# A change to a kernel

A Trainium2 kernel in raw Bass. Each change is traced through the code before it is run; then its result is given, and at the end why.

## The inputs

From the reference program:

~~~python
kernel_name = 'mk_gnn_resnorm_d1_gnn_r64_a62aba'
_drawn_inputs = setup_inputs
def setup_inputs(seed: int=0):
    np.random.seed(seed)
    _w = jnp.asarray
    def _rec_inputs():
        import jax
        import jax.numpy as jnp
        _gk = jax.random.key(seed)
        x = -0.0003713 + 1 * jax.random.normal(jax.random.fold_in(_gk, 1), (100000, 128), jnp.float32)
        src = jax.random.randint(jax.random.fold_in(_gk, 2), (50000,), 0, 100000, jnp.int32)
        dst = jnp.minimum((100000 * jax.random.uniform(jax.random.fold_in(_gk, 3), (50000,)) ** 2.0).astype(jnp.int32), 99999)
        _o = jnp.argsort(dst, stable=True)
        src = src[_o]
        dst = dst[_o]
        edge_attr_64 = 0.000155561 + 1.00019 * jax.random.normal(jax.random.fold_in(_gk, 11), (50000, 64), jnp.float32)
        return (x, src, dst, edge_attr_64)
    x, src, dst, edge_attr_64 = _rec_inputs()
    def _L0_gnn_setup():
        import jax, jax.numpy as jnp
        import numpy as np
        N, E, D, ED = (100000, 9375, 128, 64)
        RMS_EPS = 1.1920929e-07
        DEG_POWER = 0.5
        key = jax.random.key(seed)
        ks = jax.random.split(key, 12)
        s = 0.05
        return {'x': jax.random.normal(ks[0], (N, D), jnp.float32), 'edge_index': jax.random.randint(ks[1], (2, E), 0, N, jnp.int32), 'edge_attr': jax.random.normal(ks[2], (E, ED), jnp.float32), 'W1n': jax.random.normal(ks[3], (D, D), jnp.float32) * s, 'b1n': jnp.zeros((D,), jnp.float32), 'W2n': jax.random.normal(ks[4], (D, D), jnp.float32) * s, 'b2n': jnp.zeros((D,), jnp.float32), 'W1e': jax.random.normal(ks[5], (ED, D), jnp.float32) * s, 'b1e': jnp.zeros((D,), jnp.float32), 'W2e': jax.random.normal(ks[6], (D, D), jnp.float32) * s, 'b2e': jnp.zeros((D,), jnp.float32), 'gin_eps': jnp.float32(0.0), 'rms_w': jnp.ones((D,), jnp.float32)}
    _L0_gnn_all = _L0_gnn_setup()
    _L0_gnn_in = {k: v for k, v in _L0_gnn_all.items() if k in ('W1n', 'b1n', 'W2n', 'b2n', 'W1e', 'b1e', 'W2e', 'b2e', 'gin_eps', 'rms_w')}
    del _L0_gnn_all
    return {'x': x, 'src': src, 'dst': dst, 'edge_attr_64': edge_attr_64, 'L0_gnn_W1n': _L0_gnn_in['W1n'], 'L0_gnn_b1n': _L0_gnn_in['b1n'], 'L0_gnn_W2n': _L0_gnn_in['W2n'], 'L0_gnn_b2n': _L0_gnn_in['b2n'], 'L0_gnn_W1e': _L0_gnn_in['W1e'], 'L0_gnn_b1e': _L0_gnn_in['b1e'], 'L0_gnn_W2e': _L0_gnn_in['W2e'], 'L0_gnn_b2e': _L0_gnn_in['b2e'], 'L0_gnn_gin_eps': _L0_gnn_in['gin_eps'], 'L0_gnn_rms_w': _L0_gnn_in['rms_w']}
def setup_inputs(seed=0):
    import zlib
    import numpy as np
    out = dict(_drawn_inputs(seed))
    spreads = {'L0_gnn_b1n': (0.0, 0.413),
     'L0_gnn_b2n': (0.0, 0.1),
     'L0_gnn_b1e': (0.0, 2.0),
     'L0_gnn_b2e': (0.0, 2.0),
     'L0_gnn_rms_w': (1.0, 0.2)}
    factors = {'edge_attr_64': 6.833, 'L0_gnn_W1e': 6.826, 'L0_gnn_W2e': 5.415}
    for name, (base, spread) in spreads.items():
        noise = np.random.default_rng([zlib.crc32(name.encode()), seed]).standard_normal(out[name].shape)
        drawn = base * np.exp(spread * noise) if base else spread * noise
        out[name] = jnp.asarray(drawn.astype(out[name].dtype))
    for name, factor in factors.items():
        out[name] = (out[name] * factor).astype(out[name].dtype)
    return out
~~~

## The kernel

This version passes the check below. Parts that the changes do not touch are left out, as marked.

~~~python
import concourse.bass as bass
from concourse import mybir
from contextlib import ExitStack
class Count:
    def __init__(self, i, per, base, first=1, last=2):
        self.i, self.per, self.base, self.first, self.last = i, per, base, first, last
    def __add__(self, k):
        return Count(self.i, self.per, self.base + k, self.first, self.last)
    def __sub__(self, k):
        return Count(self.i, self.per, self.base - k, self.first, self.last)
    def __mul__(self, k):
        return Count(self.i, self.per * k, self.base * k, self.first, self.last)
    def __floordiv__(self, k):
        assert self.per % k == 0
        return Count(self.i, self.per // k, self.base // k, self.first, self.last)
    def below(self, limit):
        lo, hi = self.per * self.first + self.base, self.per * (self.last - 1) + self.base
        assert hi < limit or lo >= limit
        return hi < limit
    def value(self):
        return self.i * self.per + self.base if self.base >= 0 else self.i * self.per - -self.base
def build(nc, x, src, dst, edge_attr, W1n, b1n, W2n, b2n, W1e, b1e, W2e, b2e, gin_eps, rms_w, out):
    f32 = mybir.dt.float32
    bf16 = mybir.dt.bfloat16
    f16 = mybir.dt.float16
    i32 = mybir.dt.int32
    ALU = mybir.AluOpType
    ACT = mybir.ActivationFunctionType
    P = 128
    N, D = x.shape
    E, ED = edge_attr.shape
    RMS_EPS = 1.1920929e-07
    EPS_FLOOR = 1e-12
    LN_EPS = 1e-05
    TB = 4
    W = TB * P
    G = 7
    T = -(-E // (P * G * 2 * TB)) * G * 2 * TB
    TG = T // G
    SEG = P * TG
    BATCHES = T // TB
    GB = TG // TB
    PAIRS = BATCHES // 2
    REST = E - (G - 1) * SEG
    FULL_P, LAST_T = REST // TG, REST % TG
    assert 0 < FULL_P < P and 0 < LAST_T and TG % TB == 0 and BATCHES % 2 == 0
    NO_NODE = 2 * N
    XS = 34
    ER = 4
    SUMP = 4
    SPILL_LAG = 7
    CHUNK = 14
    STAGES = 3
    CHUNKS = T // CHUNK
    assert TG % CHUNK == 0 and T % CHUNK == 0
    DR = 4
    JOIN_STEP = 5
    JOIN_AT = 8
    ROWS = FULL_P // 32 * 32
    SKIP = 1000000.0
    BIG = 65536.0
    LOW = 2 * P
    HIGH = -(-N // LOW)
    HIGH += HIGH % 2
    CS = 4
    LISTS_AT, TURN_AT, JOINS_AT, OPS = 3, 36, 42, 2
    CHUNK_BITS = 2
    KCH = 1 << CHUNK_BITS
    KEYS = KCH * P
    HIGHS = -(-N // KEYS)
    DIGIT = 2048
    CANDS = -(-E // DIGIT)
    COLS = HIGHS + CANDS
    assert COLS <= W // 2 and 2 * HIGH <= HIGHS * KCH and HIGH <= W and DIGIT * CANDS < 65504
    assert E < 65504 and (N + P) * 2 < 2 ** 24
    NPP = N // P
    NREM = N - NPP * P
    BN = 16
    SPB = BN // TB
    BROWS = BN * P
    BLOCKS = -(-N // BROWS)
    LASTC = (N - (BLOCKS - 1) * BROWS) // P
    assert 0 < LASTC < BN and NREM
    STEPS = SPB * BLOCKS
    XR, AR = 4, 4
    RR, ZR = 4, 16
    OUT_LAG = 6
    OR = 4
    SPLIT = BLOCKS - 4
    ALONE = 128
    assert ALONE % (SPB * XR) == 0 and ALONE <= SPLIT * SPB
    agg_d = nc.dram_tensor("agg_scratch", (N + P, D), f32)
    agg_rows = agg_d[:, :]
    key_d = nc.dram_tensor("src_key_scratch", (T * P,), f16)
    spill_d = nc.dram_tensor("sums_scratch", (P, T, D), f32)
    with ExitStack() as ctx:
        def sb(name, shape, dt=f32):
            return ctx.enter_context(nc.sbuf_tensor(name, shape, dt))
        def sem(name):
            return ctx.enter_context(nc.semaphore(name))
        def sems(name, n):
            return [sem(f"{name}{i}") for i in range(n)]
        ident = sb("ident", [P, P])
        iota_i = sb("iota_i", [P, HIGH], i32)
        iota_h = sb("iota_h", [P, HIGH], f16)
        key_i = sb("key_i", [P, KCH], i32)
        key_no = sb("key_no", [P, KCH])
        iota_x = sb("iota_x", [P, COLS], f16)
        ones_b = sb("ones_b", [P, P], bf16)
        w1e = sb("w1e", [ED, D])
        w2e = sb("w2e", [D, D])
        w1n = sb("w1n", [D, D])
        w2n = sb("w2n", [D, D])
        b1e_c = sb("b1e_c", [D, 1])
        b1n_c = sb("b1n_c", [D, 1])
        rms_b = sb("rms_b", [P, D])
        eps1 = sb("eps1", [P, 1])
        eps_abs = sb("eps_abs", [P, 1])
        eps_sign = sb("eps_sign", [P, 1])
        eps_inv = sb("eps_inv", [P, 1])
        rms_eps = sb("rms_eps", [P, 1])
        ln_eps = sb("ln_eps", [P, 1])
        bias_r = sb("bias_r", [3, 2, D])
        bias_p = sb("bias_p", [3, 3, 2, D], bf16)
        bias = sb("bias", [P, 2, TB, D], bf16)
# ... lines 126 to 131 left out
        def sb(name, shape, dt=f32):
            return counting.enter_context(nc.sbuf_tensor(name, shape, dt))
# ... lines 134 to 139 left out
        def sb(name, shape, dt=f32):
            return listing.enter_context(nc.sbuf_tensor(name, shape, dt))
# ... lines 142 to 144 left out
        def sb(name, shape, dt=f32):
            return ctx.enter_context(nc.sbuf_tensor(name, shape, dt))
        staged = sb("staged", [P, STAGES, CHUNK, D])
        persistent, early = ctx, ctx.enter_context(ExitStack())
        def sb(name, shape, dt=f32):
            return early.enter_context(nc.sbuf_tensor(name, shape, dt))
# ... lines 151 to 171 left out
        tops_f = sb("tops_f", [1, G - 1])
        src_x = sb("src_x", [P, T], i32)
        src_top = sb("src_top", [P, T])
        cont = sb("cont", [P, T])
        length = sb("length", [P, T])
        deg = sb("deg", [P, DR, TB])
        root = sb("root", [P, 2, TB])
        ds = sb("ds", [P, 2, TB])
        digits = sb("digits", [P, KCH, COLS], f16)
        ea = sb("ea", [P, ER, 2 * TB, ED])
        highq = sb("highq", [P, ER, 2 * W], f16)
        stepping = early.enter_context(ExitStack())
        def sb(name, shape, dt=f32):
            return stepping.enter_context(nc.sbuf_tensor(name, shape, dt))
        steps = sb("steps", [P, CS, TB, LOW], f16)
        stepping.close()
        def sb(name, shape, dt=f32):
            return early.enter_context(nc.sbuf_tensor(name, shape, dt))
        picks = sb("picks", [P, 2, KCH, W], f16)
        summing = early.enter_context(ExitStack())
        def sb(name, shape, dt=f32):
            return summing.enter_context(nc.sbuf_tensor(name, shape, dt))
# ... lines 194 to 208 left out
        cand_len_i = sb("cand_len_i", [P, CANDS], i32)
        cand_low_i = sb("cand_low_i", [P, CANDS], i32)
        summing.close()
        def sb(name, shape, dt=f32):
            return early.enter_context(nc.sbuf_tensor(name, shape, dt))
        sums = sb("sums", [P, SUMP, 2 * TB, D])
        picked = sb("picked", [P, TB, COLS], f16)
        weights = sb("weights", [P, 2, TB, D])
        eaT = sb("eaT", [ED, 2, W])
        he = sb("he", [P, 2, W])
        msg = sb("msg", [P, 2, TB, D])
        early.close()
        def sb(name, shape, dt=f32):
            return persistent.enter_context(nc.sbuf_tensor(name, shape, dt))
        xn = sb("xn", [P, XR, BN, D])
# ... lines 224 to 244 left out
        ps = [ctx.enter_context(nc.psum_tensor(f"bank{i}", [P, 512], f32)) for i in range(8)]
# ... lines 246 to 288 left out
        first_picked = sem("first_picked")
        deg_picked = sem("deg_picked")
        deg_floored = sem("deg_floored")
        deg_ready = sem("deg_ready")
        root_ready = sem("root_ready")
        ds_ready = sem("ds_ready")
        eaT_done = sem("eaT_done")
        eaT_ready = sem("eaT_ready")
        h_done = sem("h_done")
        h_ready = sem("h_ready")
        m_done = sem("m_done")
        msg_ready = sem("msg_ready")
        weighed = sem("weighed")
# ... lines 302 to 340 left out
        def at(n):
            return n.value() if isinstance(n, Count) else n
        def need(eng, s, value):
            if isinstance(value, Count):
                assert value.per * value.first + value.base > 0
            if not (isinstance(value, int) and value <= 0):
                eng.wait_ge(s, at(value))
        def apart(eng, passed):
            eng.sem_inc(passed, 1)
        def run(eng, total, unroll, step, tail=0, peel=0):
            rounds = total // unroll - peel
            for n in range(unroll):
                step(n, n % unroll)
            with eng.Fori(1, rounds) as i:
                for u in range(unroll):
                    step(Count(i, unroll, u, 1, rounds), u)
            for n in range(rounds * unroll, total + tail):
                step(n, n % unroll)
# ... lines 359 to 361 left out
            def written(lo, hi):
                for n in range(lo, hi):
                    step(n, n % unroll)
            def looped(lo, hi):
                with eng.Fori(lo, hi) as i:
                    for u in range(unroll):
                        step(Count(i, unroll, u, lo, hi), u)
# ... lines 369 to 376 left out
        def solo(m):
            return m < ALONE if isinstance(m, int) else m.below(ALONE)
        def live(n, total):
            return not isinstance(n, int) or 0 <= n < total
        def late(B):
            return isinstance(B, int) and B >= BLOCKS - 2
        def scaled_steps(n, u, lag, near):
            if not isinstance(n, int) or n < STEPS + 4:
                return [(n - lag, u - lag)] if live(n - lag, STEPS) else []
            def reached(i):
                return min(STEPS + 4 - lag + 2 * (i - STEPS - 4), i - near)
            return [(m, m) for m in range(reached(n), min(reached(n + 1), STEPS))]
        def block_loads(B, ring):
            return (B // ring + 1 + (isinstance(B, int) and B == BLOCKS - 1)) * 16
        def ag_landed(B, slot):
            return block_loads(B, AR) - 16 * (slot == 0)
        def place(n, u):
            return n // SPB, (u // SPB) % XR, (u // SPB) % AR, (u % SPB) * TB
        ZERO_FIRST, ZERO_THEN = 8, 20
        ZERO_AHEAD = len(agg_zeroed)
        ZERO_TILES = -(-NPP // BN)
        ZERO_DMAS = ZERO_TILES + 2
        WEIGHTS = 8
        COUNTS = ((0, 1), (6, 7))
        def count_bank(b, j):
            return ps[COUNTS[b % 2][j // 2]][:, j % 2 * (W // 2):j % 2 * (W // 2) + COLS]
        DST_DMAS = G + 2
        ROW_BANKS = ((2, 3), (4, 5), (6, 7))
        def pair_rows(q):
            return max(0, min(2 * TB, LAST_T - q * 2 * TB)) if q * 2 < GB else 0
        def ea_dmas(q):
            return 1 if q * 2 >= GB else 3 if pair_rows(q) else 2
        def ea_loaded(b):
            q = b // 2
            return 16 * sum(ea_dmas(k) for k in range(q % ER, q + 1, ER))
        ag_zero = agg_d[0:NPP * P, :].rearrange("(p i) d -> p i d", p=P)
        def block_rows(t, B):
            lo, w = (N - BROWS * (B + 1), BN) if B < BLOCKS - 1 else (NREM, LASTC)
            return t[lo:lo + w * P, :].rearrange("(p i) d -> p i d", p=P)
        def store_step(eng, B, o, k):
            c, w = k * TB, min(TB, LASTC - k * TB)
            eng.wait_ge(fin_dve, SPB + k + 1)
            eng.wait_ge(fin_last, B * SPB + min(k + 1, SPB - 1))
            eng.dma_start(block_rows(out, B)[:, c:c + w, :], on[:, o, c:c + w, :]).then_inc(out_sent[o], 16)
        @block.sync
        def _(sp):
            def src_rows(lo, hi, s, n, landed):
                sp.dma_start(src_x[lo:hi, s * TG:s * TG + n],
                             bass.AP(src.tensor, (G - 1 - s) * SEG + lo * TG, [[TG, hi - lo], [1, n]])).then_inc(landed, 16)
# ... lines 426 to 432 left out
            def zero(first, last):
                for k in range(first, min(last, ZERO_TILES)):
                    c, w = k * BN, min(BN, NPP - k * BN)
                    need(sp, agg_zeroed[k % ZERO_AHEAD], 16 * (k // ZERO_AHEAD))
                    sp.dma_start(ag_zero[:, c:c + w, :], zeros[:, 0:w, :]).then_inc(agg_zeroed[k % ZERO_AHEAD], 16)
            zero(0, 2)
            for o, i in ((w1e[:, :], W1e), (w2e[:, :], W2e), (w1n[:, :], W1n), (w2n[:, :], W2n),
                         (b1e_c[:, :], b1e.rearrange("(p o) -> p o", o=1)),
                         (b1n_c[:, :], b1n.rearrange("(p o) -> p o", o=1)),
                         (rms_b[:, :], rms_w.rearrange("(o d) -> o d", o=1).partition_broadcast(P)),
                         (eps1[:, :], gin_eps.rearrange("(o d) -> o d", o=1).partition_broadcast(P))):
                sp.dma_start(o, i).then_inc(wts_in, 16)
            sp.dma_start(tops_i[:, :], bass.AP(dst.tensor, SEG - 1, [[SEG, 1], [SEG, G - 1]]),
                         allow_slow_non_contiguous=True).then_inc(tops_in, 16)
            sp.dma_start(cand_i[:, :], bass.AP(dst.tensor, 0, [[0, P], [DIGIT, CANDS]]),
                         allow_slow_non_contiguous=True).then_inc(cand_in, 16)
            for k, b2 in ((0, b2e), (1, b2n)):
                sp.dma_start(bias_r[:, k, :], b2.rearrange("(o d) -> o d", o=1).partition_broadcast(3)).then_inc(bias_in, 16)
# ... lines 451 to 454 left out
            def row_loads(q):
                need(sp, picks_ready, (q - ER + 1) * 2)
                sp.dma_start(highq[:, q % ER, :],
                             key_d[q * 2 * W:(q + 1) * 2 * W].rearrange("(o c) -> o c", o=1).partition_broadcast(P)
                             ).then_inc(highq_in[q % ER], 16)
            def edge_loads(q):
                s, first, v = q * 2 // GB, q * 2 * TB % TG, pair_rows(q)
                def rows(lo, hi, n):
                    sp.dma_start(ea[lo:hi, q % ER, 0:n, :].rearrange("p t d -> p (t d)"),
                                 bass.AP(edge_attr.tensor, ((G - 1 - s) * SEG + lo * TG + first) * ED,
                                         [[TG * ED, hi - lo], [1, n * ED]])).then_inc(ea_in[q % ER], 16)
                need(sp, eaT_done, (q - ER + 1) * 2)
                if s > 0:
# ... lines 468 to 473 left out
            def spill(q):
                sp.wait_ge(summed, (q + 1) * 2 * TB)
                need(sp, spilled[q % 2], 16 * (q // 2))
                sp.dma_start(spill_d[:, q * 2 * TB:(q + 1) * 2 * TB, :], sums[:, q % SUMP, :, :]).then_inc(spilled[q % 2], 16)
# ... lines 478 to 490 left out
            def load_block(tile, slot, whole, B, landed):
                if B == BLOCKS - 1:
                    sp.dma_start(tile[:, slot, 0:LASTC, :], block_rows(whole, B)).then_inc(landed, 16)
                    sp.dma_start(tile[0:NREM, slot, LASTC, :], whole[0:NREM, :]).then_inc(landed, 16)
                else:
                    sp.dma_start(tile[:, slot, :, :], block_rows(whole, B)).then_inc(landed, 16)
# ... lines 497 to 502 left out
            def wait_for_groups(B):
                groups = sp.value_load(thr_i[0:1, B:B + 1], min_val=16, max_val=16 * G)
                sp.wait_ge(group_done, groups)
# ... lines 506 to 535 left out
        def _(pool):
# ... lines 537 to 555 left out
            COUNT_LEAD = 16
            def gather(t):
                b, j = t // TB, t % TB
                if j == 0 and b < XS:
                    need(pool, counted, min(BATCHES, t - COUNT_LEAD))
                if j == 0 and b >= XS:
                    pool.wait_ge(msg_ready, b - XS + 1)
                if t == TG:
                    pool.wait_ge(src_rest, 16 * (G - 1))
                pool.indirect_dma_start(out=xs[:, b % XS, j, :], out_offset=None, in_=x,
                                        in_offset=bass.IndirectOffsetOnAxis(ap=src_x[:, t:t + 1], axis=0)
                                        ).then_inc(xs_in[b % XS], 16)
            def chunk_scatters(k):
                return 16 * sum(CHUNK - (c % (TG // CHUNK) == TG // CHUNK - 1) for c in range(k % STAGES, k + 1, STAGES))
            def reload(k):
                if k >= CHUNKS:
                    return
                for q in range(max(0, ((k + 1) * CHUNK - 1) // (2 * TB) - 1), ((k + 1) * CHUNK - 1) // (2 * TB) + 1):
                    pool.wait_ge(spilled[q % 2], 16 * (q // 2 + 1))
                if k >= STAGES:
                    pool.wait_ge(scattered[k % STAGES], chunk_scatters(k - STAGES))
                pool.dma_start(staged[:, k % STAGES, :, :], spill_d[:, k * CHUNK:(k + 1) * CHUNK, :]
                               ).then_inc(reloaded[k % STAGES], 16)
            def scatter(t):
                k, j = t // CHUNK, t % CHUNK
                if j == 0:
                    pool.wait_ge(reloaded[k % STAGES], 16 * (k // STAGES + 1))
                if j == CHUNK // 2:
                    reload(k + STAGES - 1)
                if t % TG == TG - 1:
                    return
                pool.indirect_dma_start(out=agg_rows,
                                        out_offset=bass.IndirectOffsetOnAxis(ap=sca_i[:, t:t + 1], axis=0),
                                        in_=staged[:, k % STAGES, j, :], in_offset=None,
                                        bounds_check=N - 1, oob_is_err=False).then_inc(scattered[k % STAGES], 16)
            def join(s):
                last = (s + 1) * TG // CHUNK - 1
                pool.wait_ge(joined_ready, s + 1)
                for k in range(last - STAGES + 2, last + 1):
                    pool.wait_ge(scattered[k % STAGES], chunk_scatters(k))
                if s == G - 1:
                    pool.wait_ge(scattered[(last - STAGES + 1) % STAGES], chunk_scatters(last - STAGES + 1))
                need(pool, group_done, 16 * s)
                pool.indirect_dma_start(out=agg_rows, out_offset=bass.IndirectOffsetOnAxis(ap=fin_i[:, s:s + 1], axis=0),
                                        in_=joined[:, s, :], in_offset=None, bounds_check=N + P - 1,
                                        oob_is_err=True, compute_op=ALU.add).then_inc(group_done, 16)
            def scatter_on(t):
                if t >= TG and t % TG == JOIN_AT:
                    join(t // TG - 1)
                scatter(t)
# ... lines 606 to 651 left out
        def _(act):
            def dst_rows(lo, hi, s, first, n):
                act.dma_start(dst_x[lo:hi, s, first:first + n],
                              bass.AP(dst.tensor, (G - 1 - s) * SEG + lo * TG + first - 1, [[TG, hi - lo], [1, n]])
                              ).then_inc(dst_in, 16)
# ... lines 657 to 663 left out
            act.wait_ge(consts, 4)
            act.activation(iota_h[:, :], iota_i[:, :], ACT.Copy).then_inc(iota_set, 1)
            act.wait_ge(src_parts, 1)
            act.activation(src_key[:, :], src_key_i[:, :], ACT.Copy).then_inc(src_cols, 1)
            act.activation(src_top[:, :], src_top_i[:, :], ACT.Copy).then_inc(src_cols, 1)
            act.wait_ge(high_turned, 1)
            act.activation(high_b[:, :], ps[2][0:BATCHES, :], ACT.Copy).then_inc(high_ready, 1)
            act.wait_ge(dst_in, DST_DMAS * 16)
            act.activation(dst_f[:, :, :], dst_x[:, :, :], ACT.Copy).then_inc(dst_set, 1)
            act.wait_ge(dst_cols, 1)
            act.wait_ge(iota_set, 1)
            def count_step(b, u):
                s = u % CS
                need(act, counted, b - CS + 1)
                for j in range(TB - 1):
                    act.activation(steps[:, s, j, :], iota_h[:, 0:LOW], ACT.Sign,
                                   bias=dst_step[:, bass.ds(at(b * TB + j), 1)]).then_inc(steps_ready, 1)
            run(act, BATCHES, CS, count_step)
            def take_inputs(b, u):
                act.wait_ge(eaT_done, at(b + 1))
                need(act, h_done, b - 1)
                act.activation(eaT[:, u % 2, :], ps[2][0:ED, :], ACT.Copy).then_inc(eaT_ready, 1)
            def edge_step(b):
                m, r = b - 3, (b - 3) % 2
                if 0 <= m < BATCHES:
                    act.wait_ge(root_ready, m + 1)
                    need(act, weighed, m - 1)
                    act.activation(ds[:, r, :], root[:, r, :], ACT.Copy, scale=eps_inv[:, 0:1]).then_inc(ds_ready, 1)
                if b < BATCHES:
                    act.wait_ge(h_done, b + 1)
                    need(act, m_done, b - 1)
                    act.activation(he[:, b % 2, :], ps[3][:, :], ACT.Relu, bias=b1e_c[:, 0:1]).then_inc(h_ready, 1)
                if 0 <= m < BATCHES:
                    act.wait_ge(msg_ready, m + 1)
                    act.wait_ge(ds_ready, m + 1)
                    need(act, summed, (m - 1) * TB)
                    for j in range(TB):
                        last = act.activation(weights[:, r, j, :], msg[:, r, j, :], ACT.Copy,
                                              scale=ds[:, r, j:j + 1])
                    last.then_inc(weighed, 1)
                if b + 1 < BATCHES:
                    take_inputs(b + 1, b + 1)
                m, r = b - 2, (b - 2) % 2
                if 0 <= m < BATCHES:
                    act.wait_ge(deg_ready, m + 1)
                    need(act, ds_ready, m - 1)
                    act.activation(root[:, r, :], deg[:, m % DR, :], ACT.Sqrt).then_inc(root_ready, 1)
                if b >= GB + JOIN_STEP and (b - JOIN_STEP) % GB == 0:
                    s = (b - JOIN_STEP) // GB - 1
                    act.wait_ge(tails_summed, s + 1)
                    act.activation(joined[:, s, :], ps[3][:, 0:D], ACT.Copy).then_inc(joined_ready, 1)
            act.wait_ge(eps_ready, 1)
            act.wait_ge(wts_in, 16 * WEIGHTS)
            take_inputs(0, 0)
            for b in range(BATCHES + JOIN_STEP + 1):
                edge_step(b)
            def root_variance(k, c):
                act.wait_ge(variance_ready, at(k + 1))
                need(act, rstd_ready, k - 1)
                act.activation(spread[:, c % 2, :], variance[:, c % 2, :], ACT.Sqrt, bias=ln_eps[:, 0:1],
                               scale=1.0 / D).then_inc(spread_ready, 1)
            def node_step(n, u):
                m, v, s = n - 6, (u - 6) % ZR, (u - 6) % 4
                if live(m, STEPS):
                    act.wait_ge(ssq_ready, at(m + 1))
                    need(act, z_ready, m - 3)
                    act.activation(rms[:, s, :], ssq[:, v // SPB, s * TB:s * TB + TB], ACT.Sqrt, bias=rms_eps[:, 0:1],
                                   scale=1.0 / D).then_inc(rms_ready, 1)
                m, s = n - 2, (u - 2) % 2
                if live(m, STEPS):
                    act.wait_ge(cT_done, at(m + 1))
                    need(act, hn_done, m - 1)
                    act.activation(cT[:, s, :], ps[s][:, :], ACT.Copy).then_inc(cT_ready, 1)
                m, s = n - 3, (u - 3) % 2
                if live(m, STEPS):
                    act.wait_ge(hn_done, at(m + 1))
                    need(act, o_done, m - 1)
                    act.activation(hn[:, s, :], ps[2 + s][:, :], ACT.Relu, bias=b1n_c[:, 0:1]).then_inc(hn_ready, 1)
                k, c = (n - 16) // SPB, ((u - 16) // SPB) % 4
                if u % SPB == 0 and live(k, BLOCKS) and not late(k):
# ... lines 744 to 772 left out
        def _(dve):
            done = [0]
            def link(ins):
                done[0] += 1
                ins.then_inc(dchain, 1)
                dve.wait_ge(dchain, done[0])
            dve.memset(dst_x[:, :, :], NO_NODE).then_inc(dst_padded, 1)
            dve.memset(zeros[:, :, :], 0.0).then_inc(zero_set, 1)
            dve.memset(ea[ROWS:P, :, :, :], 0.0).then_inc(ea_padded, 1)
            dve.memset(rms_eps[:, :], RMS_EPS)
            link(dve.memset(ln_eps[:, :], LN_EPS * RMS_EPS))
            def by_group(tile):
                return tile[:, :].rearrange("p (g t) -> p g t", t=TG)
# ... lines 786 to 874 left out
            def turned(k):
                for first, n in ((0, TB), (TB, G - TB)):
                    yield (slice(first, first + n),
                           ps[ROW_BANKS[k][first // TB]][:, 0:n * P].rearrange("p (g q) -> p g q", q=P))
            def make_joins():
# ... lines 880 to 956 left out
                yield
                dve.wait_ge(wts_in, 16 * WEIGHTS)
                link(dve.tensor_scalar(eps1[:, :], eps1[:, :], 1.0, None, ALU.add))
                yield
# ... lines 961 to 969 left out
                yield
                dve.reciprocal(eps_inv[:, :], eps1[:, :]).then_inc(eps_ready, 1)
                yield
            lists, joins = make_lists(), make_joins()
# ... lines 974 to 1003 left out
            def pick_column(b, c):
                return dve.tensor_scalar(picks[:, b % 2, c, :], highq[:, b // 2 % ER, b % 2 * W:(b % 2 + 1) * W], key_no[:, c:c + 1], None, ALU.is_equal)
            def pick_columns(b):
                dve.wait_ge(highq_in[0], 16)
                for c in range(KCH):
                    last = pick_column(b, c)
                last.then_inc(picks_ready, 1)
# ... lines 1011 to 1020 left out
            link(dve.tensor_scalar(digit_i[:, :, :], cnt_i[:, :, :], DIGIT - 1, None, ALU.bitwise_and))
            for half in range(2):
                dve.tensor_copy(digits[:, :, 0:HIGHS].rearrange("p (a f) h -> p f a h", f=2)[:, half, :, :],
                                digit_i[:, half, :].rearrange("p (h a) -> p a h", a=2))
            for c in range(KCH):
                last = dve.scalar_tensor_tensor(digits[:, c, HIGHS:COLS], cand_key[:, :], key_no[:, c:c + 1], cand_len[:, :],
                                                ALU.is_equal, ALU.mult)
            last.then_inc(digits_ready, 1)
            dve.memset(sums[:, SUMP - 1, 2 * TB - 1, :], 0.0)
            def degree(b, j):
                if j == 0:
                    dve.wait_ge(first_counted, b + 1)
                    need(dve, root_ready, b - DR + 1)
                if j == TB // 2:
                    dve.wait_ge(second_counted, b + 1)
                return dve.scalar_tensor_tensor(picked[:, j, :], iota_x[:, :], src_top[:, b * TB + j:b * TB + j + 1],
                                                count_bank(b, j), ALU.is_equal, ALU.mult,
                                                accum_out=deg[:, b % DR, j:j + 1])
            def floor_degrees(b):
                dve.wait_ge(deg_picked, b + 1)
                dve.scalar_tensor_tensor(deg[:, b % DR, :], deg[:, b % DR, :], 1.0, length[:, b * TB:(b + 1) * TB],
                                         ALU.max, ALU.mult).then_inc(deg_floored, 1)
            def invert_degrees(b):
                dve.wait_ge(deg_floored, b + 1)
                dve.reciprocal(deg[:, b % DR, :], deg[:, b % DR, :]).then_inc(deg_ready, 1)
            def sum_tile(b, j):
                t, q, k = b * TB + j, b // 2 % SUMP, b % 2 * TB + j
                if j == 0:
                    dve.wait_ge(weighed, b + 1)
                if k == 0 and b // 2 >= SUMP:
                    dve.wait_ge(spilled[b // 2 % 2], 16 * ((b // 2 - SUMP) // 2 + 1))
                    if b // 2 * 2 - 2 * SUMP + 2 in range(GB, BATCHES, GB):
                        dve.wait_ge(tails_summed, (b // 2 * 2 - 2 * SUMP + 2) // GB)
                need(dve, summed, t)
                dve.scalar_tensor_tensor(sums[:, q, k, :], sums[:, (q - (k == 0)) % SUMP, (k - 1) % (2 * TB), :],
                                         cont[:, t:t + 1], weights[:, b % 2, j, :],
                                         ALU.mult, ALU.add).then_inc(summed, 1)
            def messages(b):
                s = b % 2
                dve.wait_ge(xs_in[b % XS], (b // XS + 1) * 16 * TB)
                dve.wait_ge(m_done, b + 1)
                need(dve, weighed, b - 1)
                dve.tensor_tensor(msg[:, s, :, :].rearrange("p j d -> p (j d)"), ps[4 + s][:, :],
                                  xs[:, b % XS, :, :].rearrange("p j d -> p (j d)"), ALU.add).then_inc(msg_ready, 1)
            for b in range(BATCHES + 4):
                picking, found, mixed, adding = b + 1 < BATCHES, 0 <= b - 1 < BATCHES, 0 <= b - 2 < BATCHES, b >= 4
                if picking:
                    dve.wait_ge(highq_in[(b + 1) // 2 % ER], ((b + 1) // (2 * ER) + 1) * 16)
                    need(dve, second_counted, b)
                for c in range(3 + TB):
# ... lines 1071 to 1073 left out
                            column.then_inc(picks_ready, 1)
                    if found:
                        if c == 0:
                            degree(b - 1, 2)
                        if c == 1:
                            degree(b - 1, 3).then_inc(deg_picked, 1)
                        if c == 2:
                            floor_degrees(b - 1)
                        if c == 3:
                            invert_degrees(b - 1)
                    if b < BATCHES:
                        if c == 4:
                            degree(b, 0)
                        if c == 5:
                            degree(b, 1).then_inc(first_picked, 1)
                    if adding and 2 <= c < 2 + TB and (b - 4) * TB + c - 2 < T:
                        sum_tile(b - 4, c - 2)
# ... lines 1091 to 1095 left out
            def invert_spread(k, c):
                dve.wait_ge(spread_ready, at(k + 1))
                need(dve, fin_last, (k - 3) * SPB)
                dve.reciprocal(rstd[:, c, :], spread[:, c % 2, :]).then_inc(rstd_ready, 1)
            def set_offset(k, c):
                dve.wait_ge(rstd_ready, at(k + 1))
                dve.tensor_tensor(offset[:, c, :], neg_mean[:, c, :], rstd[:, c, :], ALU.mult
                                  ).then_inc(offset_ready, 1)
            def part_means(k, c):
                dve.wait_ge(parts_ready, at(k + 1))
                dve.scalar_tensor_tensor(between[:, c % 2, :], apart2[:, c % 2, :], 32.0, apart2[:, c % 2, :],
                                         ALU.mult, ALU.mult).then_inc(between_ready, 1)
                need(dve, fin_ready, (k - 3) * SPB)
                dve.tensor_scalar(neg_mean[:, c, :], mean2[:, c % 2, :], -0.5, None, ALU.mult
                                  ).then_inc(mean_ready, 1)
            def sum_parts(k, c):
                dve.wait_ge(between_ready, at(k + 1))
                dve.tensor_tensor(total[:, c % 2, :], between[:, c % 2, :], within[:, c % 2, :], ALU.add
                                  ).then_inc(total_ready, 1)
            def set_variance(k, c):
                dve.wait_ge(total_ready, at(k + 1))
                need(dve, spread_ready, k - 1)
                dve.scalar_tensor_tensor(variance[:, c % 2, :], ssq[:, c, :], LN_EPS, total[:, c % 2, :],
                                         ALU.mult, ALU.add).then_inc(variance_ready, 1)
            def chain(n, u, lag, phase, of_late, operation):
                k, c = (n - lag) // SPB, ((u - lag) // SPB) % 4
                if u % SPB == phase and live(k, BLOCKS) and late(k) == of_late:
                    operation(k, c)
# ... lines 1124 to 1209 left out
        def _(pe):
# ... lines 1211 to 1216 left out
            def count_step(b):
                s = b % CS
                for j in range(TB):
                    pe.wait_ge(high_hot, b * TB + j + 1)
                    pe.wait_ge(steps_ready, b * (TB - 1) + min(j + 1, TB - 1))
                    first, end = b == 0 and j == 0, b == BATCHES - 1 and j == TB - 1
                    for half in range(2):
                        last = pe.matmul(ps[half][:, 0:HIGH], steps[:, s, j, half * P:(half + 1) * P], oh_hi[:, s, j, :],
                                         start=first, stop=end)
                last.then_inc(counted, 1)
            def turn_rows():
                pe.wait_ge(high_ready, 1)
                pe.wait_ge(ends_ready, 1)
                for k in range(3):
                    for s in range(G):
                        last = pe.transpose(ps[ROW_BANKS[k][s // TB]][:, s % TB * P:(s % TB + 1) * P], rows_b[:, k, s, :],
                                            ident[:, :])
                last.then_inc(ends_turned, 1)
# ... lines 1235 to 1238 left out
            pe.wait_ge(cand_found, 1)
            pe.matmul(ps[2][:, 0:CANDS], ones_f[:, :], cand_own[:, :], start=True, stop=True).then_inc(cand_summed, 1)
            pe.wait_ge(cnt_ready, 1)
            pe.matmul(ps[4][:, 0:HIGH], change[:, :], cnt[:, 0, :], start=True, stop=False)
            pe.matmul(ps[4][:, 0:HIGH], corner[:, 0, :], cnt[:, 1, :], start=False, stop=True)
            pe.matmul(ps[5][:, 0:HIGH], change[:, :], cnt[:, 1, :], start=True, stop=False)
            pe.matmul(ps[5][:, 0:HIGH], corner[:, 1, :], cnt[:, 0, :], start=False, stop=True).then_inc(cnt_turned, 1)
            pe.wait_ge(wts_in, 16 * WEIGHTS)
            def pick_counts(b, s, half):
                pe.wait_ge(picks_ready, b + 1)
                need(pe, deg_picked if half else first_picked, b - 1)
                for tile in range(half * TB // 2, (half + 1) * TB // 2):
                    for c in range(KCH):
                        last = pe.matmul(count_bank(b, tile), picks[:, s, c, tile * P:(tile + 1) * P], digits[:, c, :],
                                         start=c == 0, stop=c == KCH - 1)
                last.then_inc(second_counted if half else first_counted, 1)
            def turn_inputs(b, u):
                pe.wait_ge(ea_in[b // 2 % ER], ea_loaded(b))
                for j in range(TB):
                    last = pe.transpose(ps[2][0:ED, j * P:(j + 1) * P], ea[:, b // 2 % ER, b % 2 * TB + j, :],
                                        ident[:, :])
                last.then_inc(eaT_done, 1)
            def edge_step(b, u):
                s, r = u % 2, (u - 1) % 2
                if live(b, BATCHES):
                    pe.wait_ge(eaT_ready, at(b + 1))
                    need(pe, h_ready, b)
                    need(pe, joined_ready, (b - 1 - JOIN_STEP) // GB)
                    pe.matmul(ps[3][:, :], w1e[:, :], eaT[:, s, :], start=True, stop=True).then_inc(h_done, 1)
                if live(b + 1, BATCHES):
                    turn_inputs(b + 1, u + 1)
                if live(b, BATCHES):
                    pick_counts(b, s, 0)
                if live(b - 1, BATCHES):
                    need(pe, msg_ready, b - 2)
                    pe.matmul(ps[4 + r][:, :], ones_b[:, :], bias[:, 0, :, :].rearrange("p j d -> p (j d)"),
                              start=True, stop=False)
                    pe.wait_ge(h_ready, at(b))
                    for j in range(TB):
                        last = pe.matmul(ps[4 + r][:, j * P:(j + 1) * P], he[:, r, j * P:(j + 1) * P], w2e[:, :],
                                         start=False, stop=j == TB - 1)
                    last.then_inc(m_done, 1)
                if b >= GB + JOIN_STEP and (b - JOIN_STEP) % GB == 0:
                    join_tails((b - JOIN_STEP) // GB - 1, b)
                if live(b, BATCHES):
                    pick_counts(b, s, 1)
            def join_tails(s, b):
                q, k = ((s + 1) * TG - 1) // (2 * TB) % SUMP, ((s + 1) * TG - 1) % (2 * TB)
                pe.wait_ge(summed, (s + 1) * TG)
                pe.wait_ge(h_ready, min(b + 1, BATCHES))
                pe.matmul(ps[3][:, 0:D], same[:, s, :], sums[:, q, k, :], start=True, stop=True
                          ).then_inc(tails_summed, 1)
# ... lines 1291 to 1297 left out
            pe.wait_ge(msg_ready, BATCHES)
            pe.wait_ge(deg_picked, BATCHES)
            pe.wait_ge(joined_ready, G)
            def node_step(n, u):
# ... lines 1302 to 1328 left out
                if live(m, STEPS):
                    pe.wait_ge(cT_ready, at(m + 1))
                    need(pe, hn_ready, m - 1)
                    pe.matmul(ps[2 + s][:, :], w1n[:, :], cT[:, s, :], start=True, stop=True).then_inc(hn_done, 1)
            run_nodes(pe, node_step, 4)
_INS = ['x', 'src', 'dst', 'edge_attr_64', 'L0_gnn_W1n', 'L0_gnn_b1n', 'L0_gnn_W2n', 'L0_gnn_b2n', 'L0_gnn_W1e',
        'L0_gnn_b1e', 'L0_gnn_W2e', 'L0_gnn_b2e', 'L0_gnn_gin_eps', 'L0_gnn_rms_w']
def kernel(**inputs):
# ... lines 1337 to 1342 left out
    for name in _INS:
# ... lines 1344 to 1346 left out
        args.append(nc.dram_tensor(f"in_{name}", a.shape, _mybir.dt.from_np(a.dtype), kind="ExternalInput").ap())
    out = nc.dram_tensor("out_0", arrays["in_x"].shape, _mybir.dt.float32, kind="ExternalOutput").ap()
# ... lines 1349 to 1352 left out
~~~

## The check

Each version is built for the chip and then run in the instruction-level simulator with its race detector on. The run must end, and the outputs must be finite and agree with the reference within bounds. A version can fail by a data race, a semaphore race, a deadlock, NaN or inf, wrong values, a read of memory that it has not written, or a refusal by the build. The simulator fills memory that was never written with NaN and refuses most reads of bytes that still belong to an earlier tile.

## Change 1, to the kernel above

~~~diff
--- before.py
+++ after.py
@@ -107,7 +107,7 @@
         key_no = sb("key_no", [P, KCH])
         iota_x = sb("iota_x", [P, COLS], f16)
         ones_b = sb("ones_b", [P, P], bf16)
-        w1e = sb("w1e", [ED, D])
+        w1e = sb("w1e", [2 * ED, D])
         w2e = sb("w2e", [D, D])
         w1n = sb("w1n", [D, D])
         w2n = sb("w2n", [D, D])
@@ -175,8 +175,8 @@
         cont = sb("cont", [P, T])
         length = sb("length", [P, T])
         deg = sb("deg", [P, DR, TB])
-        root = sb("root", [P, 2, TB])
-        ds = sb("ds", [P, 2, TB])
+        root = sb("root", [P, 2 * TB])
+        ds = sb("ds", [P, 2, 2 * TB])
         digits = sb("digits", [P, KCH, COLS], f16)
         ea = sb("ea", [P, ER, 2 * TB, ED])
         highq = sb("highq", [P, ER, 2 * W], f16)
@@ -212,9 +212,9 @@
         def sb(name, shape, dt=f32):
             return early.enter_context(nc.sbuf_tensor(name, shape, dt))
         sums = sb("sums", [P, SUMP, 2 * TB, D])
-        picked = sb("picked", [P, TB, COLS], f16)
+        picked = sb("picked", [P, 2, TB, COLS], f16)
         weights = sb("weights", [P, 2, TB, D])
-        eaT = sb("eaT", [ED, 2, W])
+        eaT = sb("eaT", [2 * ED, 2, W // 2])
         he = sb("he", [P, 2, W])
         msg = sb("msg", [P, 2, TB, D])
         early.close()
@@ -396,12 +396,14 @@
         ZERO_AHEAD = len(agg_zeroed)
         ZERO_TILES = -(-NPP // BN)
         ZERO_DMAS = ZERO_TILES + 2
-        WEIGHTS = 8
+        WEIGHTS = 9
         COUNTS = ((0, 1), (6, 7))
         def count_bank(b, j):
             return ps[COUNTS[b % 2][j // 2]][:, j % 2 * (W // 2):j % 2 * (W // 2) + COLS]
         DST_DMAS = G + 2
         ROW_BANKS = ((2, 3), (4, 5), (6, 7))
+        def h_bank(f):
+            return ps[2][:, W // 2:W] if f else ps[3][:, 0:W // 2]
         def pair_rows(q):
             return max(0, min(2 * TB, LAST_T - q * 2 * TB)) if q * 2 < GB else 0
         def ea_dmas(q):
@@ -436,7 +438,7 @@
                     need(sp, agg_zeroed[k % ZERO_AHEAD], 16 * (k // ZERO_AHEAD))
                     sp.dma_start(ag_zero[:, c:c + w, :], zeros[:, 0:w, :]).then_inc(agg_zeroed[k % ZERO_AHEAD], 16)
             zero(0, 2)
-            for o, i in ((w1e[:, :], W1e), (w2e[:, :], W2e), (w1n[:, :], W1n), (w2n[:, :], W2n),
+            for o, i in ((w1e[0:ED, :], W1e), (w1e[ED:2 * ED, :], W1e), (w2e[:, :], W2e), (w1n[:, :], W1n), (w2n[:, :], W2n),
                          (b1e_c[:, :], b1e.rearrange("(p o) -> p o", o=1)),
                          (b1n_c[:, :], b1n.rearrange("(p o) -> p o", o=1)),
                          (rms_b[:, :], rms_w.rearrange("(o d) -> o d", o=1).partition_broadcast(P)),
@@ -682,32 +684,35 @@
             def take_inputs(b, u):
                 act.wait_ge(eaT_done, at(b + 1))
                 need(act, h_done, b - 1)
-                act.activation(eaT[:, u % 2, :], ps[2][0:ED, :], ACT.Copy).then_inc(eaT_ready, 1)
+                act.activation(eaT[:, u % 2, :], ps[2][:, 0:W // 2], ACT.Copy).then_inc(eaT_ready, 1)
             def edge_step(b):
                 m, r = b - 3, (b - 3) % 2
-                if 0 <= m < BATCHES:
-                    act.wait_ge(root_ready, m + 1)
-                    need(act, weighed, m - 1)
-                    act.activation(ds[:, r, :], root[:, r, :], ACT.Copy, scale=eps_inv[:, 0:1]).then_inc(ds_ready, 1)
                 if b < BATCHES:
                     act.wait_ge(h_done, b + 1)
                     need(act, m_done, b - 1)
-                    act.activation(he[:, b % 2, :], ps[3][:, :], ACT.Relu, bias=b1e_c[:, 0:1]).then_inc(h_ready, 1)
+                    for f in range(2):
+                        last = act.activation(he[:, b % 2, :].rearrange("p (a f e) -> p f a e", f=2, e=P)[:, f, :, :],
+                                              h_bank(f).rearrange("p (a e) -> p a e", e=P), ACT.Relu, bias=b1e_c[:, 0:1])
+                    last.then_inc(h_ready, 1)
+                if 0 <= m < BATCHES and r == 0:
+                    q = m // 2
+                    act.wait_ge(deg_ready, q + 1)
+                    need(act, ds_ready, q)
+                    act.activation(root[:, :], deg[:, m % DR:m % DR + 2, :].rearrange("p b j -> p (b j)"), ACT.Sqrt
+                                   ).then_inc(root_ready, 1)
+                    act.wait_ge(root_ready, q + 1)
+                    need(act, weighed, m - 2)
+                    act.activation(ds[:, q % 2, :], root[:, :], ACT.Copy, scale=eps_inv[:, 0:1]).then_inc(ds_ready, 1)
                 if 0 <= m < BATCHES:
                     act.wait_ge(msg_ready, m + 1)
-                    act.wait_ge(ds_ready, m + 1)
+                    act.wait_ge(ds_ready, m // 2 + 1)
                     need(act, summed, (m - 1) * TB)
                     for j in range(TB):
                         last = act.activation(weights[:, r, j, :], msg[:, r, j, :], ACT.Copy,
-                                              scale=ds[:, r, j:j + 1])
+                                              scale=ds[:, m // 2 % 2, r * TB + j:r * TB + j + 1])
                     last.then_inc(weighed, 1)
                 if b + 1 < BATCHES:
                     take_inputs(b + 1, b + 1)
-                m, r = b - 2, (b - 2) % 2
-                if 0 <= m < BATCHES:
-                    act.wait_ge(deg_ready, m + 1)
-                    need(act, ds_ready, m - 1)
-                    act.activation(root[:, r, :], deg[:, m % DR, :], ACT.Sqrt).then_inc(root_ready, 1)
                 if b >= GB + JOIN_STEP and (b - JOIN_STEP) % GB == 0:
                     s = (b - JOIN_STEP) // GB - 1
                     act.wait_ge(tails_summed, s + 1)
@@ -1030,19 +1035,21 @@
             def degree(b, j):
                 if j == 0:
                     dve.wait_ge(first_counted, b + 1)
-                    need(dve, root_ready, b - DR + 1)
+                    need(dve, root_ready, (b - DR) // 2 + 1)
                 if j == TB // 2:
                     dve.wait_ge(second_counted, b + 1)
-                return dve.scalar_tensor_tensor(picked[:, j, :], iota_x[:, :], src_top[:, b * TB + j:b * TB + j + 1],
+                return dve.scalar_tensor_tensor(picked[:, b % 2, j, :], iota_x[:, :], src_top[:, b * TB + j:b * TB + j + 1],
                                                 count_bank(b, j), ALU.is_equal, ALU.mult,
                                                 accum_out=deg[:, b % DR, j:j + 1])
+            def pair_degrees(b):
+                return deg[:, (b - 1) % DR:(b - 1) % DR + 2, :].rearrange("p b j -> p (b j)")
             def floor_degrees(b):
                 dve.wait_ge(deg_picked, b + 1)
-                dve.scalar_tensor_tensor(deg[:, b % DR, :], deg[:, b % DR, :], 1.0, length[:, b * TB:(b + 1) * TB],
+                dve.scalar_tensor_tensor(pair_degrees(b), pair_degrees(b), 1.0, length[:, (b - 1) * TB:(b + 1) * TB],
                                          ALU.max, ALU.mult).then_inc(deg_floored, 1)
             def invert_degrees(b):
-                dve.wait_ge(deg_floored, b + 1)
-                dve.reciprocal(deg[:, b % DR, :], deg[:, b % DR, :]).then_inc(deg_ready, 1)
+                dve.wait_ge(deg_floored, b // 2 + 1)
+                dve.reciprocal(pair_degrees(b), pair_degrees(b)).then_inc(deg_ready, 1)
             def sum_tile(b, j):
                 t, q, k = b * TB + j, b // 2 % SUMP, b % 2 * TB + j
                 if j == 0:
@@ -1077,9 +1084,9 @@
                             degree(b - 1, 2)
                         if c == 1:
                             degree(b - 1, 3).then_inc(deg_picked, 1)
-                        if c == 2:
+                        if c == 2 and b % 2 == 0:
                             floor_degrees(b - 1)
-                        if c == 3:
+                        if c == 3 and b % 2 == 0:
                             invert_degrees(b - 1)
                     if b < BATCHES:
                         if c == 4:
@@ -1254,8 +1261,9 @@
                 last.then_inc(second_counted if half else first_counted, 1)
             def turn_inputs(b, u):
                 pe.wait_ge(ea_in[b // 2 % ER], ea_loaded(b))
-                for j in range(TB):
-                    last = pe.transpose(ps[2][0:ED, j * P:(j + 1) * P], ea[:, b // 2 % ER, b % 2 * TB + j, :],
+                for j in range(0, TB, 2):
+                    last = pe.transpose(ps[2][:, j // 2 * P:(j // 2 + 1) * P],
+                                        ea[:, b // 2 % ER, b % 2 * TB + j:b % 2 * TB + j + 2, :].rearrange("p t d -> p (t d)"),
                                         ident[:, :])
                 last.then_inc(eaT_done, 1)
             def edge_step(b, u):
@@ -1264,7 +1272,10 @@
                     pe.wait_ge(eaT_ready, at(b + 1))
                     need(pe, h_ready, b)
                     need(pe, joined_ready, (b - 1 - JOIN_STEP) // GB)
-                    pe.matmul(ps[3][:, :], w1e[:, :], eaT[:, s, :], start=True, stop=True).then_inc(h_done, 1)
+                    for f in range(2):
+                        last = pe.matmul(h_bank(f), w1e[f * ED:(f + 1) * ED, :], eaT[f * ED:(f + 1) * ED, s, :],
+                                         start=True, stop=True)
+                    last.then_inc(h_done, 1)
                 if live(b + 1, BATCHES):
                     turn_inputs(b + 1, u + 1)
                 if live(b, BATCHES):
~~~

### Trace

**Step 1. The diff, hunk by hunk.**
- `w1e` becomes 128 partitions, with W1e in both halves.
- `root` becomes a single `[P, 8]`, and `ds` becomes `[P, 2, 8]`.
- `picked` gains a batch slot. `eaT` becomes `[128, 2, 256]`.
- `WEIGHTS` goes from 8 to 9. `h_bank(f)` gives `ps[3][:, 0:256]` for f=0 and `ps[2][:, 256:512]` for f=1.
- The sync queue has a ninth weight DMA.
- ACT: `take_inputs` copies `ps[2][:, 0:256]`, `he` is written by two activations, and root and ds are made per pair of batches. The semaphores include `deg_ready`, `root_ready`, `ds_ready`, `weighed` and `h_ready`.
- DVE: floor and reciprocal run per pair, with a new `root_ready` threshold in `degree`.
- PE: `turn_inputs` does two 128x128 transposes. The h matmul becomes two K=64 matmuls in two banks.

**Step 2. Constants.** E=50000, so T = 7·56 = 392, TG=56, BATCHES=98 and GB=14. HIGHS=196 and CANDS=25, so COLS=221.

**Step 3. Space.** `picked` grows by 4·221·2 = 1768 B per partition and `ds` by 32 B. `eaT` falls from 4096 to 2048 B. `w1e` and `root` keep their bytes per partition. The net is -248 B. Some tiles move: `weights` and `eaT` go up by about 1.8 KB, and `he` and `msg` down by about 0.25 KB. No space refusal follows.

**Step 4. Are both w1e halves written before use?** The list has w1e twice, w2e, w1n, w2n, b1e, b1n, rms and eps, which is nine. `pe.wait_ge(wts_in, 16 * WEIGHTS)` waits for 144, the full sum of the nine, so both halves have landed.

**Step 5. Layout of the transposed inputs.** For j=0, the input is tiles 0 and 1 flattened to 128 columns. The transpose puts tile 0 on partitions 0..63 and tile 1 on 64..127, in columns 0:128. For j=2, tiles 2 and 3 go to columns 128:256. Half f therefore holds tiles 2a+f. The `he` view `"p (a f e) -> p f a e"` writes tile 2a+f at column (2a+f)·128. The values match the old layout.

**Step 6. Operand legality.** `w1e[64:128]` and `eaT[64:128]` both start at partition 64, the row tile that the Trainium skill's tensor-engine page allows, and each output is 256 fp32 columns in one bank. The two row tiles write different banks, so they do not collide with each other. The activation views are two 128-runs, with partitions in dim 0. Nothing here is refused.

**Step 7. Degrees on DVE.** At b=2, `floor_degrees(1)` waits `deg_picked` 2 and takes deg slots 0:2 and length columns 0:8. `invert_degrees(1)` waits `deg_floored` 0+1 = 1, which is the first increment. At b=98 the last call takes batch 97, slots 0:2 (96%4=0), and waits `deg_floored` 49. There are 49 pairs, so this is consistent.

Can a slot be overwritten before ACT reads it? `degree(4, 0)` waits `root_ready` (0)//2+1 = 1, the pair 0,1. `degree(5, 0)` waits 1, and `degree(6, 0)` waits 2. Batch 3 gives (-1)//2+1 = 0 and needs none, its slot being fresh. The new threshold closes this.

**Step 8. root and ds on ACT.** At m=0 (b=3): wait `deg_ready` 1, Sqrt to `root_ready` 1, wait 1, Copy to `ds_ready` 1. At m=2: `need(ds_ready, 1)` protects the single `root`. At m=4, ds slot 0 is rewritten after `weighed` 2, and batches 0 and 1 were its readers. `weights` for m=97 waits `ds_ready` 49, and reads slot 0 at columns 4..7. No hazard is found.

**Step 9. Can the later Sqrt close a cycle?** The Sqrt of pair (m, m+1) sits in ACT step m+3. `degree(m+4, 0)`, in DVE iteration m+4 at c=4, needs it. In that iteration `sum_tile(m, 0)` at c=2 already needs `weighed` m+1, from the same ACT step. ACT step m+3 needs `deg_ready` from DVE iteration m+2, and `h_done` m+4 from PE step m+3. PE step m+3's h matmul needs ACT step m+2's outputs and the end of PE step m+2, whose counts need picks from DVE iteration m+1. Every dependence points backward, so no deadlock appears. The `messages` call site is left out. Its body needs only `m_done` and `weighed` m-1.

**Step 10. Bank 2.** Which accesses to `ps[2]` are now live together? Take b=10 on PE:
- wait `eaT_ready` 11, `h_ready` 10;
- matmul f=0 to bank 3, matmul f=1 to `ps[2][:, 256:512]`, `h_done` becomes 11;
- then at once `turn_inputs(11)`: its only wait is `pe.wait_ge(ea_in[b // 2 % ER], ea_loaded(b))`, followed by two transposes into `ps[2][:, 0:256]`.

ACT step 10: wait `h_done` 11, `m_done` 9, read bank 3, read `ps[2][:, 256:512]`, `h_ready` becomes 11.

Does anything put the transposes after that second read? PE first waits for `h_ready` 11 in the `m_done` matmul of step 11, or earlier only in `join_tails`, both after `turn_inputs(11)`. The `ea_in` count comes from a load whose slot wait is `eaT_done`, which does not depend on ACT reading h of batch 10. Does anything put the read after the transposes? ACT waits for `eaT_done` 12 only in `take_inputs(11)`, after the `he` activations. Neither order is enforced.

Before the change, ACT read h only from bank 3 here, and bank 2 was already released by `eaT_ready` 11. The new read of bank 2 has no such release.

**Step 11. Do disjoint columns save it?** The bytes differ, 0:256 against 256:512, but the bank and all four quadrants are the same. The Trainium skill's PSUM page says a TensorE write and a ScalarE read of one bank and quadrant at once raise a collision, disjoint columns included, and that the guard must be by bank and quadrant. The f=0 activation runs first and may delay the second read past the transposes in time. That is timing, and no wait states it. It recurs for b=0 to 96.

**Step 12. Remaining places.** The next h matmul f=1 waits `eaT_ready` (ACT has read bank 2's lower half) and `h_ready` b (the upper half is free). `take_inputs(b+1)` is ordered by `eaT_done`, and PE uses other banks until `eaT_ready`. A transpose clearing written-bits in bank 2 leaves the h data intact, and the h matmul has `start=True` with no accumulation. `join_tails` waits `h_ready` b+1 before bank 3. The lines around `turn_inputs(0)` are left out and are not judged.

**Step 13. Weighing.** The pair bookkeeping, layout, weights count and space hold. The one fault is the unordered pair on bank 2: PE's transposes of batch b+1 against ACT's read of `h_bank(1)` for batch b. It is met from the first batch. Values would probably be right if the accesses miss each other in time. The forecast is a PSUM bank conflict, reported as a data race.

Verdict before the run: it fails with a data race (chance of passing: 15 in 100).

### Result

The version failed with a data race.

~~~text
PsumBankConflict: PSUM bank conflict (core 0): Activation READ(bank2) and the earlier PE WRITE(bank2) both use PSUM bank 2, partitions 0-31, and nothing orders them: the earlier instruction is PE instruction #820 and engine Activation is only synchronized with PE instructions through #818.
Prior Instruction I-16997 :  PE Matmult out=[dt.float32@bank2_set+128:[[512, 128], [1, 128]]] in=[dt.float32@ident_set:[[128, 128], [1, 128]], dt.float32@ea_set+384:[[2048, 128], [1, 128]]] start_tensor_calc=True stop_tensor_calc=True is_transpose=True tile_size=(128, 128) tile_position=(0, 0)  update:S[eaT_done]++1
Current Instruction I-4756 : ACT Activation out=[dt.float32@he_set+128:[[1024, 128], [256, 2], [1, 128]]] in=[dt.float32@bank2_set+256:[[512, 128], [1, 256]], dt.float32@b1e_c_set:[[1, 128], [1, 1]], 1, 0] func=ActivationFunctionType.Relu  update:S[h_ready]++1
~~~

## Trying a fix

Step 10 found this fault: `ACT Activation` I-4756 reads `bank2_set+256`, the f=1 half of `h_bank`, against PE #820, the second transpose of `turn_inputs`, at `bank2_set+128`. ACT knows PE only through #818. This repair orders that read before the next transposes; `h_ready` b + 1 does so.

~~~diff
--- before.py
+++ after.py
@@ -1278,4 +1278,5 @@
                     last.then_inc(h_done, 1)
                 if live(b + 1, BATCHES):
+                    need(pe, h_ready, b + 1)
                     turn_inputs(b + 1, u + 1)
                 if live(b, BATCHES):
~~~

`h_ready` b + 1 follows both `he` activations, so bank 2 is read before the transposes write it. ACT reaches them with `h_done` b + 1 already issued, `m_done` b - 1 from PE step b - 1, and vector work from iterations up to b - 2, so no cycle appears. No count or space changes. The residual risk is a left-out line that still expects the old per-batch counts, or a later fault that the first one hid. Chance of passing: 84 in 100.

The patched version passed the check.

The run confirms the forecast: the race is gone and no cycle or second fault shows. It was not run on a chip. The patch cures the fault and keeps the whole change. It gives up the overlap of `turn_inputs(b + 1)` with ACT's `he` reads, and `pick_counts(b, s, 0)` now queues behind the wait too. Placing it before the wait was not tried. The forecast's vector-work bound leans on the left-out call of `messages`.

## Why change 1 failed

The rule that decides the case is the Trainium skill's, from its PSUM page: engines are kept apart by bank × quadrant. It measured a TensorE write with a ScalarE read at disjoint columns, which gave a collision error and wrong reads. A chip would be harmed if the two overlap. Before the change h lay wholly in bank 3, which the transposes of `turn_inputs` never touch.

The trace in hindsight. The forecast was right. Steps 10 and 11 decided it: both orders tested for bank 2, then disjoint columns rejected by the bank × quadrant rule. Step 10 is false in "PE first waits for `h_ready` 11 in the `m_done` matmul of step 11". The h matmul of step 11 waits first, through `need(pe, h_ready, b)` with b = 11. That wait also follows `turn_inputs(11)`, so the finding stands. Step 9 is false where it says the body of `messages` "needs only `m_done` and `weighed` m-1". The body first waits on `xs_in[b % XS]`, the gathers of the same batch. In `gather` those wait on `counted`, or on `msg_ready` b-XS+1 of a much earlier batch, and at t == TG on `src_rest`. These waits point backward too, but how the Pool queue places the gathers among its other work is left out. Step 10's remark on the `ea_in` loads leans on `edge_loads`, partly left out. The failing run settles the open question whether the activation of the first half hides the overlap from the checker: it does not. The patched version passed with the pair bookkeeping unchanged, which supports steps 7 to 9 in the simulator.

To carry over. When an operand is moved into unused columns of a PSUM bank, check every other engine's access to that bank in the same quadrants, whatever its columns, for a wait in one direction or the other, since disjoint columns do not separate them.
